# A change to a kernel

A Trainium2 kernel in Tile for eight cores. Each change is traced through the code before it is run; then its result is given, and at the end why.

## The inputs

From the reference program:

~~~python
kernel_name = 'mk_conv_seq_d2_conv_nhwc512_r4_9a4b52'
~~~

The reference program's inputs, by name, type and shape, before any split over the cores:

~~~text
x: bfloat16 [8, 56, 56, 128]
L0_conv_mlp_h1_w: bfloat16 [896, 448]
L0_conv_mlp_w1_w: bfloat16 [896, 448]
L0_conv_mlp_c_w: bfloat16 [128, 128]
L0_conv_reweight_h_w: bfloat16 [128, 128]
L0_conv_reweight_w_w: bfloat16 [128, 128]
L0_conv_param_h: bfloat16 [1, 448]
L0_conv_param_w: bfloat16 [1, 448]
L1_conv_wq: bfloat16 [128, 128]
L1_conv_bq: bfloat16 [128]
L1_conv_wk: bfloat16 [128, 128]
L1_conv_bk: bfloat16 [128]
L1_conv_wv: bfloat16 [128, 128]
L1_conv_bv: bfloat16 [128]
L1_conv_wo: bfloat16 [128, 128]
L1_conv_bo: bfloat16 [128]
L1_conv_ln_gamma: bfloat16 [128]
L1_conv_ln_beta: bfloat16 [128]
L1_conv_spatial_bias: bfloat16 [59, 59]
~~~

## The kernel

This version passes the check below. Parts that the changes do not touch are left out, as marked.

~~~python
import numpy as np
import ml_dtypes
import concourse.bass as bass
import concourse.tile as tile
from concourse import mybir
from contextlib import ExitStack
BF = mybir.dt.bfloat16
F16 = mybir.dt.float16
F32 = mybir.dt.float32
ACTF = mybir.ActivationFunctionType
ALU = mybir.AluOpType
PSUM = bass.MemoryType.PSUM
ENG = mybir.EngineType
H = 56
W = 56
C = 128
NG = 8
NF = 112
TOK = H * W
QC = 448
NCHUNK = TOK // QC
def input_shard_spec():
    return {"x": (("core_a", "core_b", "hbm"), None, None, None)}
def _constants():
    t = np.arange(448)
    ke = np.arange(226, 449, 2)
    ko = np.arange(225, 449, 2)
    cst = np.zeros((512, 4, 128), np.float64)
    for grp, ks in ((0, ke), (2, ko)):
        ang = 2 * np.pi * ((np.outer(t, ks)) % 896) / 896.0
        cst[:448, grp, :NF] = np.cos(ang)
        cst[:448, grp + 1, :NF] = -np.sin(ang)
    cst = cst.reshape(4, 128, 4, 128).transpose(1, 0, 2, 3)
    n = np.arange(448)
    dst = np.zeros((NF, 4, 448), np.float64)
    for grp, ks in ((0, ke), (2, ko)):
        ang = 2 * np.pi * ((np.outer(ks, 2 * n)) % 896) / 896.0
        wgt = np.where(ks == 448, 0.5, 1.0)[:, None]
        dst[:, grp, :] = -wgt * np.cos(ang)
        dst[:, grp + 1, :] = wgt * np.sin(ang)
    sel = np.zeros((128, 2, 56), np.float64)
    for hh in range(2):
        for w in range(56):
            sel[hh * 64 + w, hh, w] = 1.0
    b16 = ml_dtypes.bfloat16
    fold = np.concatenate([sel[:, 0] + sel[:, 1], sel[:, 0] - sel[:, 1]], axis=1)
    ident = np.concatenate([sel[:, 0], sel[:, 1]], axis=1)
    eye = np.eye(128)
    s4 = np.zeros((128, 4))
    for i in range(4):
        s4[32 * i + 16, i] = 1.0
    hsel = np.zeros((128, 32))
    for i in range(4):
        hsel[32 * i : 32 * i + 16, i] = 1.0
    ssel = np.tile(np.eye(16), (8, 1))
    small = np.concatenate([fold, ident, eye, s4, hsel, ssel], axis=1)
    return (
        np.ascontiguousarray(cst.reshape(128, -1)).astype(np.float16),
        dst.reshape(NF, -1).astype(np.float16),
        small.astype(b16),
    )
NT = ((0, 128), (128, 96), (224, 128), (352, 96))
def kernel(tc, ins, outs):
    nc = tc.nc
    with ExitStack() as st:
        _body(tc, nc, ins, outs[0], st)
def _body(tc, nc, ins, out, st):
    cst_np, dst_np, small_np = _constants()
    cst_d = nc.inline_tensor(cst_np, name="dft_fwd")
    dst_d = nc.inline_tensor(dst_np, name="dft_inv")
    small_d = nc.inline_tensor(small_np, name="sel_small")
    x = ins["x"]
    xt = x.tensor if isinstance(x, bass.AP) else x
    x_off = x.offset if isinstance(x, bass.AP) else 0
    def xap(off, dims):
        return bass.AP(xt, x_off + off, dims)
    keep = st.enter_context(tc.tile_pool(name="keep", bufs=1))
    RS = W * C
    small = keep.tile([128, 404], BF, name="small")
    fold = small[:, 0:112]
    ident = small[:, 112:224]
    eye = small[:, 224:352]
    s4 = small[:, 352:356]
    hsel = small[:, 356:388]
    ssel = small[:, 388:404]
    qT = [keep.tile([128, TOK], BF, name=f"qT{g}") for g in range(2)]
    kT = [keep.tile([128, TOK], BF, name=f"kT{g}") for g in range(2)]
    vA = keep.tile([128, 24, 8, 32], BF, name="vA")
    vH = keep.tile([128, 2, 8, 32], BF, name="vH")
    x1T = keep.tile([128, TOK], BF, name="x1T")
    x1k = keep.tile([128, TOK], BF, name="x1k")
    EA = keep.tile([128, 104, 88], BF, name="EA")
    EB = keep.tile([128, 104, 56], BF, name="EB")
    EH = keep.tile([128, 56, 56], BF, name="EH")
    woP = keep.tile([128, 2, 128], BF, name="woP")
    gam = keep.tile([112, 128], BF, name="gam")
    bet = keep.tile([112, 128], BF, name="bet")
    zrow = keep.tile([1, 512], BF, name="zrow")
    epst = keep.tile([112, 1], F32, name="epst")
    borow = keep.tile([1, 128], BF, name="borow")
    ones = keep.tile([1, 448], BF, name="ones")
    frow = keep.tile([1, 128], BF, name="frow")
    lim = keep.tile([1, 2], F32, name="lim")
    nmax = keep.tile([128, 8], F32, name="nmax")
    flag = keep.tile([128, 1], mybir.dt.int32, name="flag")
    wqk = keep.tile([128, 2, 2, 4, 32], BF, name="wqk")
    wqkv = keep.tile([128, 3, 128], BF, name="wqkv")
    bcol = keep.tile([128, 2], F32, name="bcol")
    neghalf = keep.tile([112, 4], F32, name="neghalf")
    l0c = st.enter_context(tc.tile_pool(name="l0c", bufs=1))
    pro = ExitStack()
    l0 = pro.enter_context(tc.tile_pool(name="l0", bufs=1))
    l0w = pro.enter_context(tc.tile_pool(name="l0w", bufs=2))
    psm = pro.enter_context(tc.tile_pool(name="psm", bufs=1, space=PSUM))
    ps = pro.enter_context(tc.tile_pool(name="psp", bufs=6, space=PSUM))
    def bank(dt=F32, shape=(128, 512)):
        return ps.tile(list(shape), dt, name="bank", tag="bank")
    X = [l0.tile([128, 28, C], BF, name=f"X{b}") for b in range(2)]
    par = l0.tile([1, 2, 448], BF, name="par")
    cst = l0.tile([128, 4, 4, 128], F16, name="cst")
    dst = l0.tile([NF, 4, 448], F16, name="dst")
    mlp = [l0.tile([128, 7, 448], BF, name=f"mlp{b}", tag=f"mt{b}") for b in range(2)]
    wsm = l0.tile([128, 3, 128], BF, name="wsm")
    brow = l0.tile([1, 2, 128], BF, name="brow")
    mlp_names = ("L0_conv_mlp_h1_w", "L0_conv_mlp_w1_w")
    def mlp_load(eng, b):
        eng.dma_start(out=mlp[b][:], in_=ins[mlp_names[b]][:, :].rearrange("(a p) i -> p a i", p=128))
    sb = ins["L1_conv_spatial_bias"]
    warm = l0.tile([128, 512], BF, name="warm")
    nc.vector.memset(warm[:], 0.0)
    nc.vector.memset(ones[:], 1.0)
    nc.vector.memset(zrow[:], 0.0)
    nc.vector.memset(epst[:], 1e-5)
    nc.scalar.activation(lim[:, 0:1], ones[0:1, 0:1], ACTF.Exp)
    nc.gpsimd.dma_start(
        out=frow[:, 0:59], in_=sb[:, 0:1].rearrange("a b -> b a"), allow_slow_non_contiguous=True
    )
    nc.sync.dma_start(out=small[:], in_=small_d[:, :])
    nc.scalar.dma_start(out=X[1][56:64], in_=xap(0, [[RS, 8], [C, 28], [1, C]]))
    nc.sync.dma_start(out=X[1][120:128], in_=xap(0, [[RS, 8], [C, 28], [1, C]]))
    nc.scalar.dma_start(out=X[1][0:56], in_=xap(0, [[RS, 56], [C, 28], [1, C]]))
    nc.sync.dma_start(out=X[1][64:120], in_=xap(28 * C, [[RS, 56], [C, 28], [1, C]]))
    nc.gpsimd.dma_start(out=X[0][120:128], in_=xap(0, [[C, 8], [RS, 28], [1, C]]))
    nc.scalar.dma_start(out=cst[:].rearrange("p a b c -> p (a b c)"), in_=cst_d[:, :])
    nc.sync.dma_start(out=X[0][0:64], in_=xap(0, [[C, 64], [RS, 28], [1, C]]))
    nc.sync.dma_start(out=par[:, 1, :], in_=ins["L0_conv_param_w"][:, :])
    nc.sync.dma_start(out=par[:, 0, :], in_=ins["L0_conv_param_h"][:, :])
    nc.scalar.dma_start(out=X[0][64:120], in_=xap(28 * RS, [[C, 56], [RS, 28], [1, C]]))
    mlp_load(nc.scalar, 1)
    nc.scalar.dma_start(out=dst[:].rearrange("p a b -> p (a b)"), in_=dst_d[:, :])
    mlp_load(nc.scalar, 0)
    def build_tables(row, tag, pool):
        fe_d = nc.dram_tensor(f"fe_{tag}", [128], BF)
        f2_d = nc.dram_tensor(f"f2_{tag}", [127, 112], BF)
        nc.sync.dma_start(out=fe_d[:].unsqueeze(0), in_=row[:])
        f2 = pool.tile([64, 112], BF, name="f2")
        nc.sync.dma_start(out=f2[:, 55:112], in_=bass.AP(fe_d, 0, [[1, 64], [1, 57]]))
        nc.vector.tensor_copy(f2[:, 0:55], f2[:, 110:55:-1])
        nc.sync.dma_start(out=bass.AP(f2_d, 63 * 112, [[112, 64], [1, 112]]), in_=f2[:])
        nc.sync.dma_start(
            out=bass.AP(f2_d, 62 * 112, [[56, 2], [-112, 63], [1, 56]]),
            in_=bass.AP(f2_d, 64 * 112, [[56, 2], [112, 63], [1, 56]]),
        )
        def f2ap(x0, y0, dims):
            return bass.AP(f2_d, (63 + x0) * 112 + 55 + y0, dims)
        for a in range(8):
            nc.sync.dma_start(
                out=EA[16 * a : 16 * a + 16], in_=f2ap(-48 - a, -47, [[1, 16], [112, 104], [1, 88]])
            )
        for a in range(16):
            nc.sync.dma_start(
                out=EB[8 * a : 8 * a + 8], in_=f2ap(-48 - a, -55, [[1, 8], [112, 104], [1, 56]])
            )
        for a in range(16):
            off = -48 - a if a < 8 else -44 - (a - 8)
            nc.sync.dma_start(
                out=EH[8 * a : 8 * a + 8], in_=f2ap(off, -55, [[1, 8], [112, 56], [1, 56]])
            )
    for i, nm in enumerate(("L0_conv_reweight_h_w", "L0_conv_reweight_w_w", "L0_conv_mlp_c_w")):
        nc.gpsimd.dma_start(out=wsm[:, i, :], in_=ins[nm][:, :])
    for i, nm in enumerate(("L1_conv_wq", "L1_conv_wk", "L1_conv_wv")):
        nc.gpsimd.dma_start(out=wqkv[:, i, :], in_=ins[nm][:, :])
    nc.gpsimd.dma_start(out=brow[:, 0, :], in_=ins["L1_conv_bq"][:].unsqueeze(0))
    nc.gpsimd.dma_start(out=borow[:], in_=ins["L1_conv_bo"][:].unsqueeze(0))
    nc.gpsimd.dma_start(out=brow[:, 1, :], in_=ins["L1_conv_bv"][:].unsqueeze(0))
    nc.gpsimd.dma_start(out=gam[:], in_=ins["L1_conv_ln_gamma"][:].partition_broadcast(112))
    nc.gpsimd.dma_start(out=bet[:], in_=ins["L1_conv_ln_beta"][:].partition_broadcast(112))
    nc.gpsimd.memset(neghalf[:], -0.5)
    nc.gpsimd.memset(wqk[:], 0.0)
    nc.gpsimd.memset(woP[:], 0.0)
    for g in range(2):
        for i in range(4):
            r0 = 64 * g + 16 * i
            nc.gpsimd.dma_start(
                out=woP[32 * i : 32 * i + 16, g, :], in_=ins["L1_conv_wo"][r0 : r0 + 16, :]
            )
    nc.gpsimd.memset(vA[:], 0.0)
    nc.gpsimd.memset(vH[:], 0.0)
    nc.gpsimd.memset(vA[:, :, :, 16:17], 1.0)
    nc.gpsimd.memset(vH[0:64, 0, :, 16:17], 1.0)
    nc.gpsimd.memset(vH[64:128, 1, :, 16:17], 1.0)
    flip = [0]
    def evac(o, i):
        flip[0] ^= 1
        if flip[0]:
            nc.vector.tensor_copy(o, i)
        else:
            nc.scalar.copy(o, i)
    Xg = [l0.tile([128, 8, 28 * 16], BF, name=f"Xg{b}") for b in range(2)]
    def regroup(b):
        for q in range(2):
            nc.vector.tensor_copy(
                Xg[b][:, 4 * q : 4 * q + 4].rearrange("p g (j s) -> p g j s", s=16),
                X[b][:, :, 64 * q : 64 * q + 64].rearrange("p j (g s) -> p g j s", s=16),
            )
    tok = [None, None]
    U = [l0c.tile([128, 4, 2, 448], F16, name=f"U{b}", tag=f"u{b}") for b in range(2)]
    rec = [l0.tile([128, 4, 512], BF, name=f"rec{b}") for b in range(2)]
    mlpT = [l0.tile([128, 4, 896], BF, name=f"mlpT{b}") for b in range(2)]
    hsb = [(kT[1], qT[1])[b][:112, 0:1792].rearrange("p (f n) -> p f n", f=4) for b in range(2)]
    abT = l0c.tile([128, 2, 56], F32, name="abT")
    xT = l0c.tile([128, TOK], BF, name="xT")
    thr = l0.tile([112, 2, 448], F32, name="thr")
    wT = l0.tile([128, 2, 128], BF, name="wT")
    wc = l0c.tile([128, 128], F16, name="wc")
    for b in range(2):
        nc.gpsimd.memset(rec[b][:, :, 448:512], 0.0)
    def hview(ap, j):
        return ap.rearrange("p (hh j i w) -> p j i hh w", hh=2, j=7, i=4)[:, j]
    def wview(ap, j):
        return ap.rearrange("p (h ww j i) -> p j i ww h", ww=2, j=7, i=4)[:, j]
    def fold_in(b):
        for gh in range(2):
            for kt in range(4):
                rows_ = 128 if kt < 3 else 64
                p = bank()
                for gi in range(4):
                    nc.tensor.matmul(
                        p[:rows_, gi * 112 : gi * 112 + 112],
                        lhsT=Xg[b][:, 4 * gh + gi, 128 * kt : 128 * kt + rows_],
                        rhs=fold,
                        start=True,
                        stop=True,
                    )
                evac(
                    U[b][:rows_, kt].rearrange("p s (g w) -> p g s w", g=8)[:, 4 * gh : 4 * gh + 4],
                    p[:rows_, :448].rearrange("p (g s w) -> p g s w", g=4, s=2),
                )
    def exp_tables():
        fe = l0.tile([1, 128], BF, name="fe")
        nc.vector.tensor_copy(frow[:, 59:128], frow[:, 58:59].to_broadcast([1, 69]))
        nc.scalar.activation(fe[:], frow[:], ACTF.Exp)
        nc.vector.tensor_reduce(lim[:, 0:1], frow[:], axis=mybir.AxisListType.X, op=ALU.max, apply_absolute_value=True)
        nc.vector.tensor_scalar(lim[:, 0:1], lim[:, 0:1], -3.9, 3.9 * 75.0, op0=ALU.mult, op1=ALU.add)
        nc.vector.tensor_scalar_max(lim[:, 0:1], lim[:, 0:1], 0.0)
        nc.vector.tensor_tensor(lim[:, 1:2], lim[:, 0:1], lim[:, 0:1], op=ALU.mult)
        build_tables(fe, "exp", l0)
    def thresholds(b):
        p = bank()
        row = par[:, b, :].rearrange("p (h g) -> p g h", g=8) if b else par[:, b, :]
        nc.tensor.matmul(p[:112, :448], lhsT=ones[:, 0:112], rhs=row, start=True, stop=True)
        nc.scalar.activation(thr[:, b, :], p[:112, :448], ACTF.Relu)
        nc.scalar.activation(thr[:, b, :], thr[:, b, :], ACTF.Square)
    def small_weights():
        for i in range(2):
            p = bank(BF, (128, 128))
            nc.tensor.transpose(p[:], wsm[:, i, :], eye)
            evac(wT[:, i, :], p[:])
        p = bank()
        nc.tensor.matmul(p[:, :128], lhsT=wsm[:, 2, :], rhs=eye, start=True, stop=False)
        nc.tensor.matmul(p[:, :128], lhsT=eye, rhs=eye, start=False, stop=True)
        evac(wc[:], p[:, :128])
        brp = l0.tile([1, 2, 2, 4, 32], BF, name="brp")
        nc.gpsimd.memset(brp[:], 0.0)
        for i in range(2):
            nc.gpsimd.tensor_copy(
                wqk[:, i, :, :, 0:16], wqkv[:, i, :].rearrange("p (g i d) -> p g i d", g=2, i=4)
            )
            nc.gpsimd.tensor_copy(
                brp[:, i, :, :, 0:16], brow[:, i, :].rearrange("p (g i d) -> p g i d", g=2, i=4)
            )
        p = bank()
        for i in range(2):
            for g in range(2):
                nc.tensor.matmul(
                    p[:, 2 * i + g : 2 * i + g + 1],
                    lhsT=brp[:, i, g].rearrange("p i d -> p (i d)"),
                    rhs=ones[:, 0:1],
                    start=True,
                    stop=True,
                )
        bvc = l0.tile([128, 2, 32], BF, name="bvc")
        e16 = l0.tile([1, 32], BF, name="e16")
        nc.vector.memset(bvc[:], 0.0)
        nc.vector.memset(e16[:], 0.0)
        nc.vector.memset(e16[:, 16:17], 1.0)
        nc.vector.tensor_copy(bcol[:], p[:, 0:2])
        nc.vector.tensor_copy(bvc[:, :, 16:17], p[:, 2:4].unsqueeze(2))
        p = bank()
        for g in range(2):
            nc.tensor.matmul(p[0:32, 0:128], lhsT=bvc[:, g, :], rhs=woP[:, g, :], start=g == 0, stop=False)
        nc.tensor.matmul(p[0:32, 0:128], lhsT=e16[:], rhs=borow[:], start=False, stop=True)
        nc.vector.tensor_tensor(woP[0:32, 0, :], woP[0:32, 0, :], p[0:32, 0:128], op=ALU.add)
    def mlp_transpose(b):
        for nt, (n0, nn) in enumerate(NT):
            p = bank(BF, (128, 896))
            for ob in range(7):
                nc.tensor.transpose(
                    p[:nn, ob * 128 : ob * 128 + 128], mlp[b][:, ob, n0 : n0 + nn], eye
                )
            evac(mlpT[b][:nn, nt, :], p[:nn, :])
    def x_transpose():
        for j in range(7):
            p = bank()
            for i in range(4):
                nc.tensor.matmul(
                    p[:, i * 112 : i * 112 + 112], lhsT=X[1][:, 4 * j + i, :], rhs=ident, start=True, stop=True
                )
            evac(wview(xT[:], j), p[:, :448].rearrange("p (i hh w) -> p i hh w", i=4, hh=2))
    def spectrum(b):
        hs = hsb[b]
        for par_i in range(2):
            pr = bank()
            pi = bank()
            for ri, pp in enumerate((pr, pi)):
                for kt in range(4):
                    rows_ = 128 if kt < 3 else 64
                    nc.tensor.matmul(
                        pp[:, :448],
                        lhsT=cst[:rows_, kt, 2 * par_i + ri, :],
                        rhs=U[b][:rows_, kt, par_i, :],
                        start=kt == 0,
                        stop=kt == 3,
                    )
            s0 = l0w.tile([112, 448], F32, name="s0", tag="s0")
            s1 = l0w.tile([112, 448], F32, name="s1", tag="s1")
            nc.scalar.activation(s0[:], pr[:112, :448], ACTF.Square)
            nc.scalar.activation(s1[:], pi[:112, :448], ACTF.Square)
            nc.vector.tensor_add(s0[:], s0[:], s1[:])
            nc.vector.tensor_tensor(s1[:], s0[:], thr[:, b, :], op=ALU.is_lt)
            for ri, pp in enumerate((pr, pi)):
                nc.vector.scalar_tensor_tensor(
                    hs[:, 2 * par_i + ri, :], pp[:112, :448], 1.0 / 448.0, s1[:], op0=ALU.mult, op1=ALU.mult
                )
    def inverse(b):
        for nt, (n0, nn) in enumerate(NT):
            p = bank()
            for grp in range(4):
                nc.tensor.matmul(
                    p[:nn, :448],
                    lhsT=dst[:, grp, n0 : n0 + nn],
                    rhs=hsb[b][:, grp, :],
                    start=grp == 0,
                    stop=False,
                )
            hh = nt // 2
            t0 = 2 * (n0 - 224 * hh)
            for g in range(8):
                nc.tensor.matmul(
                    p[:nn, g * 56 : g * 56 + 56],
                    lhsT=Xg[b][:, g, t0 : t0 + 2 * nn : 2],
                    rhs=ident[:, hh * 56 : hh * 56 + 56],
                    start=False,
                    stop=g == 7,
                )
            evac(rec[b][:nn, nt, 0:448], p[:nn, :448])
    def mix(b):
        tok[b] = (l0, l0c)[b == 0].tile([128, 28, C], BF, name=f"tok{b}", tag=f"mt{b}")
        for g in range(8):
            p = bank()
            for nt, (n0, nn) in enumerate(NT):
                for hh in range(2):
                    nc.tensor.matmul(
                        p[64 * hh : 64 * hh + 64, :448],
                        lhsT=rec[b][:nn, nt, 56 * g : 56 * g + 64],
                        rhs=mlpT[b][:nn, nt, 448 * hh : 448 * hh + 448],
                        start=nt == 0,
                        stop=nt == 3,
                    )
            evac(tok[b][:, :, 16 * g : 16 * g + 16], p[:, :448].rearrange("p (j s) -> p j s", s=16))
    pmean = [psm.tile([128, 512], F32, name=f"pmean{b}") for b in range(2)]
    def warmup(n):
        p = pmean[0]
        for _ in range(n):
            nc.tensor.matmul(p[:], lhsT=warm[:, 0:128], rhs=warm[:], start=True, stop=True)
    def mean_x(b):
        for j in range(28):
            nc.tensor.matmul(
                pmean[b][:, :56], lhsT=X[b][:, j, :], rhs=fold[:, 0:56], start=j == 0, stop=False,
                skip_group_check=True,
            )
    def mean_tok(b):
        for j in range(28):
            nc.tensor.matmul(
                pmean[b][:, :56], lhsT=tok[b][:, j, :], rhs=fold[:, 0:56], start=False, stop=j == 27,
                skip_group_check=True,
            )
    def mean_weights(b):
        mz = kT[0][:, 0:960].rearrange("p (t n) -> p t n", t=4)
        nc.gpsimd.memset(mz, 0.0)
        for nt, (n0, nn) in enumerate(NT):
            p = bank()
            for ob in range(7):
                nc.tensor.matmul(
                    p[:nn, 0:16], lhsT=mlp[b][:, ob, n0 : n0 + nn], rhs=ssel, start=ob == 0, stop=ob == 6
                )
            nc.scalar.copy(mz[:nn, nt, 112:128], p[:nn, 0:16])
        return mz
    def mean_rec(b, mz):
        for g in range(8):
            for nt, (n0, nn) in enumerate(NT):
                nc.tensor.matmul(
                    pmean[b][:, :56],
                    lhsT=mz[:nn, nt, 112 - 16 * g : 240 - 16 * g],
                    rhs=rec[b][:nn, nt, 56 * g : 56 * g + 56],
                    start=False,
                    stop=g == 7 and nt == 3,
                    skip_group_check=True,
                )
    def mean_close(b):
        mT = l0w.tile([128, 56], BF, name="mT", tag="mT")
        nc.vector.tensor_scalar(mT[:], pmean[b][:, :56], 1.0 / 56.0, None, op0=ALU.mult)
        pa = bank()
        nc.tensor.matmul(pa[:, :56], lhsT=wT[:, b, :], rhs=mT[:], start=True, stop=True)
        nc.scalar.copy(abT[:, b, :], pa[:, :56])
    def pre_sum(b, j, view, pb=bank):
        p = pb()
        nc.tensor.matmul(p[:, :448], lhsT=wc[:], rhs=view(xT[:], j), start=True, stop=False)
        for i in range(4):
            nc.tensor.matmul(
                p[:, i * 112 : i * 112 + 112], lhsT=tok[b][:, 4 * j + i, :], rhs=ident, start=False, stop=i == 3
            )
        return p[:, :448].rearrange("p (i hh w) -> p i hh w", i=4, hh=2)
    warmup(10)
    regroup(1)
    fold_in(1)
    mean_x(1)
    x_transpose()
    warmup(12)
    thresholds(1)
    thresholds(0)
    exp_tables()
    spectrum(1)
    regroup(0)
    fold_in(0)
    mean_x(0)
    mlp_transpose(1)
    inverse(1)
    spectrum(0)
    mix(1)
    small_weights()
    mz = mean_weights(0)
    mlp_transpose(0)
    inverse(0)
    mean_tok(1)
    mean_close(1)
    mean_rec(0, mz)
    mean_close(0)
    tA = l0c.tile([128, TOK], BF, name="tA", tag="u0")
    tB = l0c.tile([128, TOK], BF, name="tB", tag="u1")
    for j in range(7):
        src = pre_sum(1, j, wview)
        sc = abT[:, 0, :].rearrange("p (ww j i) -> p j i ww", ww=2, j=7)[:, j].unsqueeze(3).to_broadcast([128, 4, 2, 56])
        nc.vector.tensor_tensor(wview(tB[:], j), src, sc, op=ALU.mult)
    mix(0)
    def combine(j, src=None):
        if src is None:
            src = pre_sum(0, j, hview)
        sc = abT[:, 1, :].rearrange("p (hh j i) -> p j i hh", hh=2, j=7)[:, j].unsqueeze(3).to_broadcast([128, 4, 2, 56])
        nc.vector.tensor_tensor(hview(tA[:], j), src, sc, op=ALU.mult)
    def finish_x1(j, add, copy, edge):
        sl = slice(j * QC, j * QC + QC)
        add.tensor_tensor(x1T[:, sl], tA[:, sl], tB[:, sl], op=ALU.add)
        xv = x1T[:, sl].rearrange("p (a w) -> p a w", a=8)
        copy(
            x1k[:, 384 * j : 384 * j + 384].rearrange("p (t a b) -> p a t b", t=3, a=8),
            xv[:, :, 0:48].rearrange("p a (t b) -> p a t b", t=3)[:, :, :, ::-1],
        )
        edge(x1k[:, 2688 + 64 * j : 2752 + 64 * j].rearrange("p (a b) -> p a b", a=8), xv[:, :, 48:56][:, :, ::-1])
    def make_k(pb, j, g, copy=nc.vector.tensor_copy):
        n0, n1 = 384 * j, 384 * j + 384 if j < 7 else TOK
        p = pb()
        nc.tensor.matmul(
            p[:, : n1 - n0],
            lhsT=wqk[:, 1, g].rearrange("p i d -> p (i d)"),
            rhs=x1k[:, n0:n1],
            start=True,
            stop=True,
        )
        copy(kT[g][:, n0:n1], p[:, : n1 - n0])
    def make_q(pb, j, g, on_act=False):
        sl = slice(j * QC, j * QC + QC)
        p = pb()
        nc.tensor.matmul(
            p[:, :448], lhsT=wqk[:, 0, g].rearrange("p i d -> p (i d)"), rhs=x1T[:, sl], start=True, stop=True
        )
        if on_act:
            nc.scalar.activation(qT[g][:, sl], p[:, :448], ACTF.Identity, bias=bcol[:, g : g + 1])
        else:
            nc.vector.tensor_scalar_add(qT[g][:, sl], p[:, :448], bcol[:, g : g + 1])
    def make_v(pb, j, copy):
        p = pb()
        for i in range(3):
            kt = 3 * j + i
            nc.tensor.matmul(
                p[:, i * 128 : i * 128 + 128],
                lhsT=x1k[:, 128 * kt : 128 * kt + 128],
                rhs=wqkv[:, 2, :],
                start=True,
                stop=True,
            )
        copy(vA[:, 3 * j : 3 * j + 3, :, 0:16], p[:, :384].rearrange("p (t h d) -> p t h d", t=3, h=8))
    def make_vh(pb):
        p = pb()
        for i in range(2):
            nc.tensor.matmul(
                p[64 * i : 64 * i + 64, 0:128], lhsT=x1k[:, 3072:3136], rhs=wqkv[:, 2, :], start=True, stop=True
            )
        for i in range(2):
            nc.vector.tensor_copy(
                vH[64 * i : 64 * i + 64, i, :, 0:16],
                p[64 * i : 64 * i + 64, 0:128].rearrange("p (h d) -> p h d", h=8),
            )
    vcopy, acopy, pcopy = nc.vector.tensor_copy, nc.scalar.copy, nc.gpsimd.tensor_copy
# ... lines 525 to 536 left out
    for j in range(3, 7):
        finish_x1(j, nc.gpsimd if j > 3 else nc.vector, pcopy, pcopy)
    pro.close()
    att = ExitStack()
    wk = att.enter_context(tc.tile_pool(name="wk", bufs=4, reuse_waits="tile"))
    wk1 = att.enter_context(tc.tile_pool(name="wk1", bufs=2, reuse_waits="tile"))
    pS = att.enter_context(tc.tile_pool(name="pS", bufs=2, space=PSUM, reuse_waits="tile"))
    pO = att.enter_context(tc.tile_pool(name="pO", bufs=1, space=PSUM, reuse_waits="tile"))
    def spare(g):
        return lambda: pO.tile([128, 512], F32, name="pmisc", tag=f"po{g}")
    blocks = [(QC * b, QC) for b in range(NCHUNK - 1)]
    blocks += [(TOK - QC, QC // 2), (TOK - QC // 2, QC // 2)]
    HB = NCHUNK - 1
    units = []
    for b, (_, nq) in enumerate(blocks):
        w = QC // nq
        full = [[(b, g, tuple(range(kt, kt + w)), i) for kt in range(0, 24, w) for i in range(4)] for g in range(2)]
        edge = [(b, 2, (24,), i) for i in range(4)]
        units += [full[0], edge if b <= HB else [], full[1]]
    steps = []
    lead = sum(units[: 3 * HB], [])
# ... lines 558 to 563 left out
    pmh = wk1.tile([128, 4, QC], BF, name="pmh", bufs=1)
    def window(kt, b):
        q0, nq = blocks[b]
        r0, nr = q0 // 56, nq // 56
        if kt < 21:
            hb, wc_ = kt // 3, kt % 3
            dh = r0 - 8 * hb + 48
            dw = 32 - 16 * wc_
            return EA[:, dh : dh + nr, dw : dw + 56]
        dh = r0 - 16 * (kt - 21) + 48
        return EB[:, dh : dh + nr, :]
    pr_of = {}
    def score(n):
        grp = steps[n]
        nu = len(grp)
        sp = pS.tile([128, 3, 512], F32, name="sp", tag="sp")
        pr = pr_of[n] = wk.tile([128, 3, QC], BF, name="pr", tag="pr", bufs=11)
        for u, (b, g, kts, i) in enumerate(grp):
            q0, nq = blocks[b]
            if g < 2:
                for x_, kt in enumerate(kts):
# ... lines 585 to 590 left out
                    )
            else:
                for gg in range(2):
                    for hf in range(2):
# ... lines 595 to 602 left out
    def weigh(n):
        grp = steps[n]
        nu = len(grp)
        pr = pr_of.pop(n)
        if grp[0][:2] == (HB, 2):
            pm = pmh[:, grp[0][3] : grp[0][3] + nu, :]
        else:
            pm = wk.tile([128, 3, QC], BF, name="pm", tag="pm", bufs=5)
        u = 0
        while u < nu:
            v = u
            while v < nu and grp[v][:3] == grp[u][:3]:
                v += 1
            b, g, kts, _ = grp[u]
            nq = blocks[b][1]
            if g < 2:
                for x_, kt in enumerate(kts):
# ... lines 620 to 625 left out
                    )
            else:
                nc.vector.tensor_tensor(
                    pm[:, u:v, :].rearrange("p u (x r w) -> p (u x) r w", x=2, r=4),
# ... lines 630 to 635 left out
    def po_tile(b, g):
        if (b, g) not in po_of:
            po_of[(b, g)] = pO.tile([128, 512], F32, name="po", tag=f"po{g}")
        return po_of[(b, g)]
    def edge_values(b, i, gg, hf, cols, src, start, stop):
        nc.tensor.matmul(
            po_tile(b, gg)[32 * i : 32 * i + 32, cols],
            lhsT=vH[:, hf, 4 * gg + i, :],
            rhs=src[:, 224 * gg : 224 * gg + 224],
            start=start,
            stop=stop,
            skip_group_check=True,
        )
    def back(n):
        pm = pm_of.pop(n)
        for u, (b, g, kts, i) in enumerate(steps[n]):
            nq = blocks[b][1]
            if g < 2:
# ... lines 654 to 666 left out
                if kts[-1] == 23 and i == 3 and (g == 1 or b > HB):
                    start_finish(b, g)
            else:
                for gg in range(2):
                    for hf in range(QC // 224 if b < HB else 1):
                        edge_values(
                            b, i, gg, hf, slice(224 * hf, 224 * hf + 224), pm[:, u, :],
# ... lines 674 to 677 left out
    def gather_out(q0, nq, stage, pool):
        nt = nq // 112
        every = pool.tile([128, 8, 128 * nt], BF, name="every", tag=f"every{nt}", bufs=2 if nt == 4 else 1)
# ... lines 681 to 684 left out
        nc.sync.dma_start(
            out=bass.AP(
                out.tensor if isinstance(out, bass.AP) else out,
                q0 * C,
                [[128 * nt, 112], [TOK * C, 8], [1, 128 * nt]],
# ... lines 690 to 692 left out
    def stage_tile(pool, nt):
        stage = pool.tile([128, 128 * nt], BF, name="stage", tag=f"stage{nt}")
        nc.gpsimd.memset(stage[96:128, :], 0.0)
        return stage[:]
    def project(o, ctx, g, t, start, stop, skip=False):
        nc.tensor.matmul(o, lhsT=ctx[:, t :: ctx.shape[1] // 112], rhs=woP[:, g, :], start=start, stop=stop, skip_group_check=skip)
    def finish(b, g, nq, po, pool, spare, xs, after, gather_out, last=None):
        nt = nq // 112
        gap = 2 if b < HB - 1 else 1
        tail = last is not None and g == 1
        cr = pool.tile([128, QC], BF, name="cr", tag="cr")[:, :nq]
        if tail:
            nc.vector.tensor_copy(cr[:, :112], po[:, :112])
            nc.scalar.copy(cr[:, 112:], po[:, 112:nq])
        else:
            nc.vector.tensor_copy(cr, po[:, :nq])
        yield 3
# ... lines 710 to 714 left out
        rf = pool.tile([112, 16], F32, name="rf", tag="rf")[:, : 4 * nt]
        nc.vector.reciprocal(rf, pd[:112, : 4 * nt])
        rc = pool.tile([112, 16, 32], BF, name="rc", tag="rc")
# ... lines 718 to 720 left out
        for t in range(nt):
            nc.tensor.matmul(
                pb[:, 112 * t : 112 * t + 112],
                lhsT=rc[:, 4 * t : 4 * t + 4].rearrange("p i d -> p (i d)"),
                rhs=eye[:112, :112],
                start=True,
                stop=True,
            )
        cn = pool.tile([128, QC], BF, name="cn", tag=f"cn{g}")[:, :nq]
# ... lines 730 to 735 left out
        stt = pool.tile([112, 4, 6], F32, name="stt", tag="stt")
        mv = pool.tile([112, 4, 2], F32, name="mv", tag="mv")
        rstd = pool.tile([112, 4], F32, name="rstd", tag="rstd")
        y = pool.tile([112, 4, 128], F32, name="y", tag="y", bufs=1)
# ... lines 740 to 762 left out
        for t in range(nt):
            o = pj[:112, 128 * t : 128 * t + 128]
            project(o, ctx_of[(b, 0)], 0, t, True, False)
            project(o, cn, 1, t, False, False)
            nc.tensor.matmul(o, lhsT=xs[:, t::nt], rhs=eye, start=False, stop=True)
            yield gap
        rs = pool.tile([112, 4, 128], F32, name="rs", tag="rs", bufs=1)
# ... lines 770 to 794 left out
    def norms(j, pb):
        sl = slice(j * QC, j * QC + QC)
        tiles = (qT[0], qT[1], kT[0], kT[1])
        sq = wk1.tile([128, 4, QC], BF, name="sq", tag="sq", bufs=1)
# ... lines 799 to 807 left out
    def raise_flag():
        nm = wk1.tile([128, 1], BF, name="nm", bufs=1)
        nc.vector.tensor_reduce(nm[:], nmax[:, 0:7], axis=mybir.AxisListType.X, op=ALU.max)
        yield 3
        p = spare(0)()
        nc.tensor.matmul(p[0:1, 0:128], lhsT=nm[:], rhs=eye, start=True, stop=True)
        row = wk1.tile([1, 128], F32, name="row", bufs=1)
        nc.vector.tensor_copy(row[:], p[0:1, 0:128])
        yield 3
        top = wk1.tile([1, 2], F32, name="top", bufs=1)
        fl1 = wk1.tile([1, 8], BF, name="fl1", bufs=1)
# ... lines 819 to 827 left out
        fl = wk1.tile([128, 8], BF, name="fl", bufs=1)
        nc.vector.tensor_copy(fl[:], p[:, 0:8])
        yield 3
        fla = wk1.tile([128, 8, 8], BF, name="fla", bufs=1)
# ... lines 832 to 835 left out
        fl2 = wk1.tile([128, 8], F32, name="fl2", bufs=1)
# ... lines 837 to 841 left out
    def open_last(b):
# ... lines 843 to 851 left out
        for t in range(nt):
            o = pj[:112, 128 * t : 128 * t + 128]
            nc.tensor.matmul(o, lhsT=xs[:, t::nt], rhs=eye, start=False, stop=False, skip_group_check=True)
            project(o, ctx_of[(b, 0)], 0, t, False, False, True)
            yield 1
# ... lines 857 to 871 left out
    def start_finish(b, g):
        q0, nq = blocks[b]
        jobs.append(
            finish(
                b, g, nq, po_of.pop((b, g)), wk1, spare(g), x1T[:, q0 : q0 + nq], after_half(b),
                lambda stage: gather_out(q0, nq, stage, wk1),
                last_of if b > HB else None,
            )
        )
    def early():
        todo = [lambda b: make_v(b, 0, vcopy)]
        for j in range(1, 8):
            todo.append(lambda b, j=j: make_k(b, j, 0))
            todo.append(lambda b, j=j: make_v(b, j, vcopy))
        for n, item in enumerate(todo):
            item(spare(n % 2))
            yield
    def produce():
        pb = spare(1)
        make_q(pb, 0, 1)
        yield 3
        for j in (7, 0, 1, 2, 3, 4, 5, 6):
            make_k(pb, j, 1)
            yield 3
        make_vh(pb)
        yield 3
    active = []
    def tick():
        while jobs:
            active.append([0, jobs.pop(0)])
        for e in list(active):
            if e[0] > 0:
                e[0] -= 1
                if e[0] > 0:
                    continue
            try:
                e[0] = next(e[1])
            except StopIteration:
                active.remove(e)
    MD = 8
    def delay(n):
        return max(0, MD - max(0, n - 20) // 3)
    def guarded():
        with ExitStack() as es:
            gp = es.enter_context(tc.tile_pool(name="gp", bufs=1))
            gw = es.enter_context(tc.tile_pool(name="gw", bufs=2))
            gS = es.enter_context(tc.tile_pool(name="gS", bufs=4, space=PSUM))
            gO = es.enter_context(tc.tile_pool(name="gO", bufs=1, space=PSUM))
            f4 = gp.tile([1, 128], BF, name="f4")
            nc.vector.tensor_scalar(f4[:], frow[:], 4.0, None, op0=ALU.mult)
            build_tables(f4, "raw", gp)
            stages = gp.tile([128, NCHUNK, 512], BF, name="stages")
            one = gp.tile([128, 128], BF, name="one")
            shift = gp.tile([128, QC], BF, name="shift")
            nc.vector.memset(one[:], 1.0)
            nc.vector.memset(shift[:], 0.0)
            with tc.For_i(0, NCHUNK, 1) as c:
                cols = bass.ds(c * QC, QC)
                drow = bass.ds(c * 8, 56)
                qc = [gp.tile([128, QC], BF, name=f"qc{g}") for g in range(2)]
                xc = gp.tile([128, QC], BF, name="xc")
                ta = gp.tile([128, 56, 88], BF, name="ta")
                tb = gp.tile([128, 56, 56], BF, name="tb")
                th = gp.tile([64, 8, 56], BF, name="th")
# ... lines 936 to 941 left out
                def biases(kt):
                    if kt < 21:
                        dh, dw = 48 - 8 * (kt // 3), 32 - 16 * (kt % 3)
                        return ta[:, dh : dh + 8, dw : dw + 56]
                    if kt < 24:
                        dh = 48 - 16 * (kt - 21)
                        return tb[:, dh : dh + 8, :]
                    return th[:]
                def scores(g, i, kt, shift=None):
                    r = 128 if kt < 24 else 64
                    p = gS.tile([128, 512], F32, name="gs", tag="gs")
                    nc.tensor.matmul(
# ... lines 954 to 958 left out
                    )
                    nc.tensor.matmul(p[:r, :QC], lhsT=eye[:r, :r], rhs=biases(kt), start=False, stop=shift is None)
                    if shift is not None:
                        nc.tensor.matmul(p[:r, :QC], lhsT=one[:, 0:r], rhs=shift, start=False, stop=True)
                    return r, p
                def misc():
                    return gO.tile([128, 512], F32, name="gm", tag="gm")
                for g in range(2):
                    po = gO.tile([128, 512], F32, name="gpo", tag=f"gpo{g}")
                    for i in range(4):
                        top = gw.tile([128, QC], F32, name="top", tag="top")
                        for kt in range(25):
                            r, p = scores(g, i, kt)
                            if kt == 0:
                                nc.vector.tensor_copy(top[:], p[:, :QC])
                            else:
                                nc.vector.tensor_tensor(top[:r], top[:r], p[:r, :QC], op=ALU.max)
                        tob = gw.tile([128, QC], BF, name="tob", tag="tob")
                        nc.vector.tensor_copy(tob[:], top[:])
                        pm_ = misc()
                        for t in range(4):
                            nc.tensor.matmul(
                                pm_[:112, 128 * t : 128 * t + 128],
                                lhsT=tob[:, 112 * t : 112 * t + 112],
                                rhs=eye,
                                start=True,
                                stop=True,
                            )
                        m4 = gw.tile([112, 4], BF, name="m4", tag="m4")
# ... lines 988 to 995 left out
                        for t in range(4):
                            nc.tensor.matmul(
                                pn[0:1, 112 * t : 112 * t + 112],
                                lhsT=m4[:, t : t + 1],
                                rhs=eye[:112, :112],
                                start=True,
                                stop=True,
                            )
                        nc.vector.tensor_copy(shift[0:1, :], pn[0:1, :QC])
                        for kt in range(25):
                            r, p = scores(g, i, kt, shift[:])
                            pe = gw.tile([128, QC], BF, name="pe", tag="pe")
                            nc.scalar.activation(pe[:r], p[:r, :QC], ACTF.Exp, scale=0.25)
                            vv = vA[:, kt, 4 * g + i, :] if kt < 24 else vH[0:64, 0, 4 * g + i, :]
                            nc.tensor.matmul(
                                po[32 * i : 32 * i + 32, :QC],
# ... lines 1012 to 1051 left out
~~~

## The check

Each version is built for the chip and then run in the instruction-level simulator with its race detector on. The run must end, and the outputs must be finite and agree with the reference within bounds. A version can fail by a data race, a semaphore race, a deadlock, NaN or inf, wrong values, a read of memory that it has not written, or a refusal by the build. The simulator fills memory that was never written with NaN and refuses most reads of bytes that still belong to an earlier tile. Tile gives a tile its slot at its first write; tiles of one tag take their slots in the order in which the code first writes them, while other ready work may be reordered; a deadlock over slots is found when the kernel is built. The race detector takes semaphore waits and drains, with what follows from them, as order. Queue order serves between TensorE's matmuls and transposes, except in the row-tile case below; on another engine it does not order a compute instruction's write after an earlier compute instruction's read, whatever the distance. It also counts as data races, when nothing orders them, two engines on one PSUM bank and 32-partition quadrant, reads included; two matmuls from different row tiles of one tiling mode into one bank and quadrant; and two Pool instructions in which different Q7 cores both read or both write the same 16 partitions, the cores being counted from each operand's start partition. A wait on an engine's compute instruction covers its earlier compute instructions. Most reads of SBUF or PSUM bytes last written under another tensor's name are refused, padding included.

## Change 1, to the kernel above

~~~diff
--- before.py
+++ after.py
@@ -32,12 +32,12 @@
         cst[:448, grp + 1, :NF] = -np.sin(ang)
     cst = cst.reshape(4, 128, 4, 128).transpose(1, 0, 2, 3)
     n = np.arange(448)
-    dst = np.zeros((NF, 4, 448), np.float64)
+    dst = np.zeros((NF, 4, 480), np.float64)
     for grp, ks in ((0, ke), (2, ko)):
         ang = 2 * np.pi * ((np.outer(ks, 2 * n)) % 896) / 896.0
         wgt = np.where(ks == 448, 0.5, 1.0)[:, None]
-        dst[:, grp, :] = -wgt * np.cos(ang)
-        dst[:, grp + 1, :] = wgt * np.sin(ang)
+        dst[:, grp, :448] = -wgt * np.cos(ang)
+        dst[:, grp + 1, :448] = wgt * np.sin(ang)
     sel = np.zeros((128, 2, 56), np.float64)
     for hh in range(2):
         for w in range(56):
@@ -118,13 +118,14 @@
     X = [l0.tile([128, 28, C], BF, name=f"X{b}") for b in range(2)]
     par = l0.tile([1, 2, 448], BF, name="par")
     cst = l0.tile([128, 4, 4, 128], F16, name="cst")
-    dst = l0.tile([NF, 4, 448], F16, name="dst")
-    mlp = [l0.tile([128, 7, 448], BF, name=f"mlp{b}", tag=f"mt{b}") for b in range(2)]
+    dst = l0.tile([NF, 4, 480], F16, name="dst")
+    mlpf = [l0.tile([128, 28 * C], BF, name=f"mlp{b}", tag=f"mt{b}") for b in range(2)]
+    mlp = [m[:, 0 : 7 * 448].rearrange("p (a n) -> p a n", a=7) for m in mlpf]
     wsm = l0.tile([128, 3, 128], BF, name="wsm")
     brow = l0.tile([1, 2, 128], BF, name="brow")
     mlp_names = ("L0_conv_mlp_h1_w", "L0_conv_mlp_w1_w")
     def mlp_load(eng, b):
-        eng.dma_start(out=mlp[b][:], in_=ins[mlp_names[b]][:, :].rearrange("(a p) i -> p a i", p=128))
+        eng.dma_start(out=mlp[b], in_=ins[mlp_names[b]][:, :].rearrange("(a p) i -> p a i", p=128))
     sb = ins["L1_conv_spatial_bias"]
     warm = l0.tile([128, 512], BF, name="warm")
     nc.vector.memset(warm[:], 0.0)
@@ -206,7 +207,10 @@
             nc.vector.tensor_copy(o, i)
         else:
             nc.scalar.copy(o, i)
-    Xg = [l0.tile([128, 8, 28 * 16], BF, name=f"Xg{b}") for b in range(2)]
+    Xf = [l0.tile([128, 8 * 448 + 64], BF, name=f"Xg{b}") for b in range(2)]
+    Xg = [f[:, 0 : 8 * 448].rearrange("p (g t) -> p g t", g=8) for f in Xf]
+    for b in range(2):
+        nc.vector.memset(Xf[b][:, 8 * 448 :], 0.0)
     def regroup(b):
         for q in range(2):
             nc.vector.tensor_copy(
@@ -215,6 +219,10 @@
             )
     tok = [None, None]
     U = [l0c.tile([128, 4, 2, 448], F16, name=f"U{b}", tag=f"u{b}") for b in range(2)]
+    for b in range(2):
+        nc.vector.memset(U[b][64:128, 3], 0.0)
+    nc.gpsimd.memset(mlpf[0][:, 7 * 448 :], 0.0)
+    nc.gpsimd.memset(mlpf[1][:, 7 * 448 :], 0.0)
     rec = [l0.tile([128, 4, 512], BF, name=f"rec{b}") for b in range(2)]
     mlpT = [l0.tile([128, 4, 896], BF, name=f"mlpT{b}") for b in range(2)]
     hsb = [(kT[1], qT[1])[b][:112, 0:1792].rearrange("p (f n) -> p f n", f=4) for b in range(2)]
@@ -236,8 +244,8 @@
                 p = bank()
                 for gi in range(4):
                     nc.tensor.matmul(
-                        p[:rows_, gi * 112 : gi * 112 + 112],
-                        lhsT=Xg[b][:, 4 * gh + gi, 128 * kt : 128 * kt + rows_],
+                        p[:, gi * 112 : gi * 112 + 112],
+                        lhsT=Xf[b][:, 448 * (4 * gh + gi) + 128 * kt :][:, :128],
                         rhs=fold,
                         start=True,
                         stop=True,
@@ -306,7 +314,7 @@
             p = bank(BF, (128, 896))
             for ob in range(7):
                 nc.tensor.transpose(
-                    p[:nn, ob * 128 : ob * 128 + 128], mlp[b][:, ob, n0 : n0 + nn], eye
+                    p[:, ob * 128 : ob * 128 + 128], mlpf[b][:, 448 * ob + n0 : 448 * ob + n0 + 128], eye
                 )
             evac(mlpT[b][:nn, nt, :], p[:nn, :])
     def x_transpose():
@@ -324,11 +332,10 @@
             pi = bank()
             for ri, pp in enumerate((pr, pi)):
                 for kt in range(4):
-                    rows_ = 128 if kt < 3 else 64
                     nc.tensor.matmul(
                         pp[:, :448],
-                        lhsT=cst[:rows_, kt, 2 * par_i + ri, :],
-                        rhs=U[b][:rows_, kt, par_i, :],
+                        lhsT=cst[:, kt, 2 * par_i + ri, :],
+                        rhs=U[b][:, kt, par_i, :],
                         start=kt == 0,
                         stop=kt == 3,
                     )
@@ -347,8 +354,8 @@
             p = bank()
             for grp in range(4):
                 nc.tensor.matmul(
-                    p[:nn, :448],
-                    lhsT=dst[:, grp, n0 : n0 + nn],
+                    p[:, :448],
+                    lhsT=dst[:, grp, n0 : n0 + 128],
                     rhs=hsb[b][:, grp, :],
                     start=grp == 0,
                     stop=False,
@@ -357,15 +364,16 @@
             t0 = 2 * (n0 - 224 * hh)
             for g in range(8):
                 nc.tensor.matmul(
-                    p[:nn, g * 56 : g * 56 + 56],
-                    lhsT=Xg[b][:, g, t0 : t0 + 2 * nn : 2],
+                    p[:, g * 56 : g * 56 + 56],
+                    lhsT=Xf[b][:, 448 * g + t0 : 448 * g + t0 + 256 : 2],
                     rhs=ident[:, hh * 56 : hh * 56 + 56],
                     start=False,
                     stop=g == 7,
                 )
             evac(rec[b][:nn, nt, 0:448], p[:nn, :448])
     def mix(b):
-        tok[b] = (l0, l0c)[b == 0].tile([128, 28, C], BF, name=f"tok{b}", tag=f"mt{b}")
+        tokf = (l0, l0c)[b == 0].tile([128, 28 * C], BF, name=f"tok{b}", tag=f"mt{b}")
+        tok[b] = tokf[:].rearrange("p (j c) -> p j c", j=28)
         for g in range(8):
             p = bank()
             for nt, (n0, nn) in enumerate(NT):
@@ -379,10 +387,9 @@
                     )
             evac(tok[b][:, :, 16 * g : 16 * g + 16], p[:, :448].rearrange("p (j s) -> p j s", s=16))
     pmean = [psm.tile([128, 512], F32, name=f"pmean{b}") for b in range(2)]
-    def warmup(n):
-        p = pmean[0]
+    def warmup(n, rhs):
         for _ in range(n):
-            nc.tensor.matmul(p[:], lhsT=warm[:, 0:128], rhs=warm[:], start=True, stop=True)
+            nc.tensor.matmul(pmean[0][:, :448], lhsT=warm[:, 0:128], rhs=rhs, start=True, stop=True)
     def mean_x(b):
         for j in range(28):
             nc.tensor.matmul(
@@ -431,12 +438,12 @@
                 p[:, i * 112 : i * 112 + 112], lhsT=tok[b][:, 4 * j + i, :], rhs=ident, start=False, stop=i == 3
             )
         return p[:, :448].rearrange("p (i hh w) -> p i hh w", i=4, hh=2)
-    warmup(10)
+    warmup(11, warm[:, :448])
     regroup(1)
     fold_in(1)
     mean_x(1)
     x_transpose()
-    warmup(12)
+    warmup(12, Xg[1][:, 0, :])
     thresholds(1)
     thresholds(0)
     exp_tables()
~~~

### Trace

1. The diff, in order.
   - `_constants`: `dst` grows from 448 to 480 columns per group, with the last 32 zero.
   - SBUF tiles: `dst` becomes `[112, 4, 480]`. `mlpf[b]` is flat `[128, 3584]` under tags `mt0`/`mt1`, and `mlp[b]` is a view of its first 3136 columns. `mlp_load` writes that view.
   - `Xf[b]` is flat `[128, 3648]`, `Xg[b]` views 3584 columns, and a VectorE memset covers the last 64.
   - New memsets: `U[b][64:128, 3]` on VectorE, and the `mlpf` tails on GpSimd.
   - `fold_in`, `mlp_transpose` and `inverse` write 128 PSUM partitions instead of `rows_` or `nn`. `spectrum` contracts over 128 rows for every `kt`.
   - `mix`: the `tok` tile is flat with a 3-D view.
   - `warmup` takes its moving operand as an argument and writes 448 columns of `pmean[0]`. The calls become 11 with `warm` and 12 with `Xg[1][:, 0, :]`.

2. `dst`. The host array is `[112, 4, 480]` and reshapes to 1920 columns. The tile's rearrange also gives 1920, so the one DMA still covers it. `dst[:, grp, n0 : n0 + 128]` ends at 128, 256, 352 and 480 over `NT`. The last stop equals the width, and the DMA writes the 32 zero columns.

3. `Xf` bounds in `fold_in`. The slice starts at `448 * (4 * gh + gi) + 128 * kt`. First trip: 0..128. Middle trip, group 3, kt 3: 1344+384 = 1728..1856, where 1792..1856 belongs to group 4. Last trip, group 7, kt 3: 3136+384 = 3520..3648, the exact width. Are the bytes past a group written? Group 4 is written by the `q=1` copy of `regroup(b)`, earlier in the code, and 3584..3648 by the memset under the same tile. Tile orders both before the matmul.

4. `fold_in` output. For kt 3, partitions 64..127 of the bank receive products of the next group's tokens. `evac` still reads `p[:rows_, :448]` with `rows_` = 64, so they go nowhere. The four column slices cover 0..448, each with `start=True, stop=True`. Clearing the bank's bits by a later start harms nothing, since no slice accumulates later.

5. `spectrum` with 128 rows. Rows 64..127 of `U[b][:, 3]` are read now; who writes them? `nc.vector.memset(U[b][64:128, 3], 0.0)` covers both parities and all 448 columns. `evac` writes only rows 0..63 of kt 3. On the other operand, `cst` is built with 512 rows of which 448 are filled, and the whole tile is loaded, so its rows 64..127 of kt 3 are zero. Zero times zero adds nothing. `tA` and `tB` take the `u0`/`u1` slots only after every reader of `U`, and the memset is merely an earlier first write.

6. `mlp_transpose`. The source is `448 * ob + n0` to `+128`. First: 0..128. Middle, ob 3, n0 128: 1472..1600, crossing nothing. Last, ob 6, n0 352: 3040..3168, passing the loaded 3136 by 32 columns. The GpSimd memset wrote 3136..3584. The transpose output is bf16 `[128, 128]` in the 1792-byte bank tile, with unit step and even runs. `evac` reads `p[:nn, :]`, so the extra partitions stay unread.

7. Tag `mt1` in `l0`. `mlpf[1]` is first written by its load or its memset, both before `tok[1]` in code. `tok[1]` waits for the last accessor, `mlp_transpose(1)`, which comes before `mix(1)`. `mean_weights(0)` reads only `mlp[0]`, and `tok[0]` lives in `l0c`, so no cycle over slots arises. `mix` fills all of `tok[b]` in eight 16-column strips, as the view's 28 by 128 requires.

8. `inverse`. For nt 1, t0 = 256; for nt 3, t0 = 2*(352-224) = 256. The slice ends at 448*7+512 = 3648 with step 2 and 128 elements, in bounds and written. The matmul chain covers partitions 0..127 uniformly: grp 0 starts the bank, and later matmuls add in columns it set. `evac` reads `p[:nn, :448]`, so the foreign token rows are discarded.

9. `warmup`. The second call reads `Xg[1][:, 0, :]`, written by `regroup(1)`. `warm` as stationary is all zeros and x is finite, so the result is zero. `mean_x(0)` later opens `pmean[0][:, :56]` with `start` at j == 0, and every mean matmul names those 56 columns. `pmean` is allocated before the call.

10. Engines. The new memsets target SBUF; the VectorE one at partition 64 has no tensor inputs. The GpSimd ones span all partitions, so each core stays on its own. PSUM gains no new reader, and no smaller row tile is introduced: `spectrum` loses its 64-row matmul.

11. Space in bytes per partition during the prologue.
    - `keep`: 808+25088+12288+1024+12544+18304+11648+6272+512+512+1024+4+256+896+256+8+32+4+1024+768+8+16 = 93296.
    - `l0c`: `U` 14336, `abT` 448, `xT` 6272, `wc` 256, `tok0` 7168 = 28480.
    - `l0`: X 14336, par 1792, cst 4096, dst 3840, mlpf 14336, wsm 768, brow 512, warm 1024, Xf 14592, rec 8192, mlpT 14336, thr 3584, wT 512, fe 256, f2 224, brp 1024, bvc and e16 192 = 83616.
    - `l0w`: s0 and s1 7168, mT 224 = 7392.
    - The sum is 212784.
    - 32-byte padding adds 24 (small), 28, 24, 28, 24, 16 (epst, lim, flag, bcol, neghalf) and 32 (mT), or 176, giving 212960.

12. Does that fit? The Trainium skill's SBUF page gives 224 KiB active less 16 KiB of descriptor scratch, about 208 KiB, or 212992. The printed tiles leave 32 bytes. Growth over the passing version is 256 (dst) + 896 (`mt0`) + 256 (Xf) = 1408; `mt1` was already 7168 through `tok1`. The sum stays under the figure. Whether the builder reserves a few more bytes is not shown, and lines 525 to 536 are left out, so the fit is narrow but not refuted.

13. Weighing. Every widened read lands on bytes written under the same tile's name, and every widened output is cut back by `evac`. The riskiest new read is rows 64..127 of `U[b][:, 3]`, closed by the memset with the zero `cst` rows. The remaining danger is a build refusal over space, with 32 bytes counted free. The forecast is a pass, with that reservation.

Verdict before the run: it passes the check (chance of passing: 70 in 100).

### Result

The version was refused by the build.

~~~text
ValueError: Not enough space for pool "l0w" with 7.25 kb per partition, max_allocated=0 in MemoryType.SB. There was 7.125 kb per partition left
Pool allocated at kernel.py:132
~~~

## Trying a fix

The build refuses pool `l0w`: its 7.25 kb is 7424 bytes (`s0` and `s1` 7168, `mT` padded to 256), and 7.125 kb, or 7296, are left after the pools opened before it. The shortage is 128 bytes. The trace's printed tiles would leave 7456; the other 160 are not explained by printed lines. The change adds 1408 bytes in `l0`: 256 for `dst`, 256 for `Xf`, 896 for `mlpf[0]`, now `28 * C` = 3584 columns under `mt0`. No reader needs them all: `mlp_transpose` ends at 2688 + 352 + 128 = 3168. A repair has to free at least 128 bytes. Cutting `mlpf` to 3168 columns frees 832 and keeps every widened read; cutting `warm` to 448 columns would free exactly 128, without margin.

~~~diff
--- before.py
+++ after.py
@@ -120,5 +120,5 @@
     cst = l0.tile([128, 4, 4, 128], F16, name="cst")
     dst = l0.tile([NF, 4, 480], F16, name="dst")
-    mlpf = [l0.tile([128, 28 * C], BF, name=f"mlp{b}", tag=f"mt{b}") for b in range(2)]
+    mlpf = [l0.tile([128, 7 * 448 + 32], BF, name=f"mlp{b}", tag=f"mt{b}") for b in range(2)]
     mlp = [m[:, 0 : 7 * 448].rearrange("p (a n) -> p a n", a=7) for m in mlpf]
     wsm = l0.tile([128, 3, 128], BF, name="wsm")
~~~

Tag `mt0` falls from 7168 to 6336 bytes, so 8128 are left for the 7424 of `l0w`, a margin of 704. Tag `mt1` keeps 7168 through `tok1`, which shares it as before with a smaller tile. The memsets from column 3136 now cover exactly the 32 columns read past the load. `keep` and `l0c` are unchanged, so the later pools see no growth. The remaining risk is a race or value fault that the refusal hid. Chance of passing: 87 in 100.

The patched version passed the check.

The pass confirms that the prologue now fits and that no race or wrong value lay behind the refusal; the patched version was not run on a chip. The patch cures the fault for the check by freeing real space. Every widened read and output stays. Given up are the 416 columns of each `mlpf` tile beyond 3168, which no printed line reads as `mlpf`.

## Why change 1 failed

An SBUF tag takes its largest tile, padded to 32 bytes, times its buffers, and pools that are open together add up. Before the change `l0` was 1408 bytes smaller, so `l0w` had 8704 bytes to take its space from and 1280 to spare. That margin protected these lines, and the growth exceeds it by 128. Tag `mt1` added nothing, because `tok1` already set its size.

On a chip. The build refuses this version, so no program exists and nothing reaches a chip.

The trace in hindsight. Steps 11 and 12 reached the right place, but the closing went wrong. The tile sums recount correctly: 205536 padded bytes stand before `l0w`, and 7424 bring the total to 212960. Step 12 then set this against 212992, taking the SBUF page's "about 208 KiB" as an exact ceiling, and closed with 32 bytes free. By the message 160 bytes fewer were left than this count gives; no printed line shows what takes them, and lines 525 to 536 are left out.

What the printed code did show is a sum within 32 bytes of an approximate limit, with growth of 1408. That left the fit undecided and does not support a confident forecast of a pass. Step 13 named the refusal as the remaining danger and still forecast a pass at 70. The reads and writes traced in steps 2 to 10 hold in the patched version, which keeps those lines except the width of `mlpf`; its tail memsets now end at column 3168 where step 6 counted 3584.

To carry over. When a change pads SBUF tiles in pools that are open together, add every pool with its 32-byte padding and compare the growth with the spare bytes. A total a few dozen bytes under the approximate 208 KiB does not show that it fits.
